# A change to a kernel

A Trainium2 kernel in raw Bass for eight cores. Each change is traced through the code before it is run; then its result is given, and at the end why.

## The inputs

From the reference program:

~~~python
kernel_name = 'mk_cond_resid_d1_seqx_r2_7c2c72'
_drawn_inputs = setup_inputs
def setup_inputs(seed: int=0):
    np.random.seed(seed)
    _w = jnp.asarray
    def _rec_inputs():
        import jax
        import jax.numpy as jnp
        _rk = jax.random.key(seed)
        x = 7.22e-05 + 1 * jax.random.normal(jax.random.fold_in(_rk, 1), (32, 512, 512), jnp.float32)
        _lenS = 512 - jax.random.randint(jax.random.fold_in(_rk, 7), (32,), 0, max(1, 512 // 4) + 1, jnp.int32)
        _lenS2 = 512 - jax.random.randint(jax.random.fold_in(_rk, 8), (32,), 0, max(1, 512 // 4) + 1, jnp.int32)
        cond_512 = 0.0061147 + 1.02565 * jax.random.normal(jax.random.fold_in(_rk, 11), (32, 256), jnp.float32)
        return (x, cond_512)
    x, cond_512 = _rec_inputs()
    def _L0_cond_setup():
        import jax, jax.numpy as jnp
        import numpy as np
        import math
        HEAD_NUM = 16
        EPS = 1e-08
        def modulated_linear(x, s, aff_w, aff_b, w, b):
            style = s @ aff_w.T + aff_b
            w_mod = w[None, :, :] * style[:, None, :]
            demod = jax.lax.rsqrt(jnp.sum(w_mod * w_mod, axis=2) + EPS)
            w_mod = w_mod * demod[:, :, None]
            return jnp.einsum('bni,boi->bno', x, w_mod) + b
        key = jax.random.key(seed)
        ks = jax.random.split(key, 6)
        B, N, F, S = (8, 512, 512, 256)
        return {'x': jax.random.normal(ks[0], (B, N, F), dtype=jnp.float32), 's': jax.random.normal(ks[1], (B, S), dtype=jnp.float32), 'k_aff_w': jax.random.normal(ks[2], (F, S), dtype=jnp.float32) * 0.02, 'k_aff_b': jnp.ones((F,), dtype=jnp.float32), 'k_w': jax.random.normal(ks[3], (F, F), dtype=jnp.float32) * 0.02, 'k_b': jnp.zeros((F,), dtype=jnp.float32), 'o_aff_w': jax.random.normal(ks[4], (F, S), dtype=jnp.float32) * 0.02, 'o_aff_b': jnp.ones((F,), dtype=jnp.float32), 'o_w': jax.random.normal(ks[5], (F, F), dtype=jnp.float32) * 0.02, 'o_b': jnp.zeros((F,), dtype=jnp.float32)}
    _L0_cond_all = _L0_cond_setup()
    _L0_cond_in = {k: v for k, v in _L0_cond_all.items() if k in ('k_aff_w', 'k_aff_b', 'k_w', 'k_b', 'o_aff_w', 'o_aff_b', 'o_w', 'o_b')}
    del _L0_cond_all
    return {'x': x, 'cond_512': cond_512, 'L0_cond_k_aff_w': _L0_cond_in['k_aff_w'], 'L0_cond_k_aff_b': _L0_cond_in['k_aff_b'], 'L0_cond_k_w': _L0_cond_in['k_w'], 'L0_cond_k_b': _L0_cond_in['k_b'], 'L0_cond_o_aff_w': _L0_cond_in['o_aff_w'], 'L0_cond_o_aff_b': _L0_cond_in['o_aff_b'], 'L0_cond_o_w': _L0_cond_in['o_w'], 'L0_cond_o_b': _L0_cond_in['o_b']}
def setup_inputs(seed=0):
    import zlib
    import numpy as np
    out = dict(_drawn_inputs(seed))
    spreads = {'L0_cond_k_aff_b': (1.0, 0.2),
     'L0_cond_k_b': (0.0, 0.1),
     'L0_cond_o_aff_b': (1.0, 0.2),
     'L0_cond_o_b': (0.0, 0.1)}
    factors = {}
    for name, (base, spread) in spreads.items():
        noise = np.random.default_rng([zlib.crc32(name.encode()), seed]).standard_normal(out[name].shape)
        drawn = base * np.exp(spread * noise) if base else spread * noise
        out[name] = jnp.asarray(drawn.astype(out[name].dtype))
    for name, factor in factors.items():
        out[name] = (out[name] * factor).astype(out[name].dtype)
    return out
~~~

## The kernel

This version passes the check below.

~~~python
from contextlib import ExitStack
import concourse.bass as bass
from concourse import mybir
from concourse.alu_op_type import AluOpType as ALU
F32 = mybir.dt.float32
F32R = mybir.dt.float32r
ACT = mybir.ActivationFunctionType
AX_X = mybir.AxisListType.X
P = 128
CORES = 8
B = 32 // CORES
N, F, S = 512, 512, 256
H, D = 16, 32
C = F // P
SC = S // P
HC = H // C
G = N // P
Q = 4
QT = P // Q
PAIRS = QT // 2
OCT = QT // 8
BLK = 2 * H
NQ = B * Q
SCALE = float(D) ** -0.5
EPS = 1e-8
DMA = 16
AFF_BK, AFF_BO, BIAS_O, BIAS_KO = (C * n for n in range(4))
BIAS_K = 4 * C
COND = BIAS_K + H
PAIR_MASK = COND + SC * 32
PART = PAIR_MASK + 2
IDENT = PART + B
CONSTS = IDENT + P
HALF = P // 2
ITEMS = [("k", b, c, None) for b in range(B) for c in range(C)]
ITEMS += [("o", b, c, None) for b in range(B - 1) for c in range(C)]
ITEMS += [("o", B - 1, c, half) for half in range(2) for c in range(C)]
FIRST_O = B * C
LAST_O = FIRST_O + (B - 1) * C
ROUNDS = NQ // 2
FILLS = [[8, 9], [10, 11], [12, 13], [14, 15], [16, 17], [18, 19], [20, 21], [22, 23]]
AFTER = FILLS[-1][-1] + 1
SPLITS = {3: ("o", 0), 5: ("o", 1), 7: ("o", 2)}
HEADS = {0: [4, 5, 6, 7], 2: [8, 9], 3: [10, 11], 4: [12, 13], 5: [14, 15]}
BIASES = {3: 0, 4: 1, 6: 2}
AV_FIRST = (4, 6)
def in_other_bank(p):
    return 2 <= p < C or p >= AFTER and (p - AFTER) % 4 >= 2
def in_front(p):
    return max((o for o in range(p) if (in_other_bank(o), o % 2) == (in_other_bank(p), p % 2)), default=None)
def splits_in_front(kind, b):
    return b - 1 if kind == "k" else B - 1 + b
def place_of(c, hh):
    return C * hh + c
def build(nc, x, consts_in, turn_in, k_aff_t, k_w_t, o_aff_t, o_w_t, out):
    x_v = x.rearrange("b (c p) n -> b c p n", p=P)
    out_v = out.rearrange("b (c p) n -> b c p n", p=P)
    wk_v = k_w_t.rearrange("(c p) o -> c p o", p=P)
    with ExitStack() as ctx:
        def sb(name, shape, dtype=F32):
            return ctx.enter_context(nc.sbuf_tensor(name, shape, dtype))
        consts = sb("consts", [P, CONSTS])
        to_group = sb("to_group", [P, HC, P])
        wk = sb("wk", [P, 2, C, F], F32R)
        wo = sb("wo", [P, 2, C, F], F32R)
        style = sb("style", [P, 2, C, B])
        style_sq = sb("style_sq", [P, 2, C, 32])
        var_k = sb("var_k", [P, C, B])
        root_of_k = sb("root_of_k", [P, H, B])
        demod_k = sb("demod_k", [P, H, B])
        root_of_ko = sb("root_of_ko", [P, C, B])
        demod_ko = sb("demod_ko", [P, C, B])
        var_o = sb("var_o", [P, C, B])
        root_of_o = sb("root_of_o", [P, C, B])
        demod_o = sb("demod_o", [P, C, B])
        small = sb("small", [P, 1])
        xs = sb("xs", [P, B, C, N])
        split = sb("split", [P, 2, 2, C, N], F32R)
        ks = sb("ks", [P, G, C, P])
        kt_in = sb("kt_in", [P, H, P])
        kt = sb("kt", [P, P, H])
        kd = sb("kd", [P, G, 2 * PAIRS, BLK])
        vs = sb("vs", [P, Q * OCT, P])
        ex = sb("ex", [P, 2, 512])
        mx = sb("mx", [P, 2, 32])
        inv = sb("inv", [P, 2, 32])
        weights = sb("weights", [P, 2, 2, 512])
        pt = sb("pt", [P, 2, G, OCT, P])
        ot = sb("ot", [P, 2, H, P])
        oc = sb("oc", [P, G, C, P])
        aff_o = sb("aff_o", [P, SC, F])
        rows_o = sb("rows_o", [P, F])
        prob, turned = weights[:, 0, :, :], weights[:, 1, :, :]
        wk_t = ks[:, :, :, :].rearrange("p g c t -> p g (c t)")
        wk_of = kt_in[:, :, :].rearrange("p h t -> p (h t)").rearrange("p (c f) -> p c f", c=C)
        wk_sq = ot[:, 0, :, :].rearrange("p h t -> p (h t)").rearrange("p (c f) -> p c f", c=C)
        wo_sq = ot[:, 1, :, :].rearrange("p h t -> p (h t)").rearrange("p (c f) -> p c f", c=C)
        wo_t = oc[:, :, :, :].rearrange("p g c t -> p g (c t)")
        aff_k = vs[:, :, :].rearrange("p u f -> p (u f)")[:, 0:SC * F].rearrange("p (k f) -> p k f", k=SC)
        ot_last = ot[:, (B - 1) % 2, :, :].rearrange("p h t -> p (h t)").rearrange("p (s h t) -> p s h t", s=2, h=H)
        oc_last = oc[:, :, :, :].rearrange("p g c t -> p (g c t)").rearrange("p (s g c t) -> p s g c t", s=2, g=G, c=C)
        ident = consts[:, IDENT:IDENT + P]
        cond = consts[:, COND:COND + SC * 32].rearrange("p (k b) -> p k b", k=SC)
        part = consts[:, PART:PART + B]
        pair_mask = consts[:, PAIR_MASK:PAIR_MASK + 2]
        names = """
            consts_loaded turn_loaded aff_o_loaded wo_loaded zeroed
            style_k_ps style_o_ps var_k_ps turned_k_ps var_o_ps wk_squared wo_squared wk_hi wk_lo wo_hi wo_lo
            padded parts_ps parts_out factors_k factors_ko factors_o root_k root_ko root_o split_hi split_lo proj_ps
            wk_act half_ps kt_act kt_dve oc_act proj_out kt_ready kd_landed s_ps v_ps
            max_ready shifted exp_ready sum_ready inv_ready inv_masked
            prob_ready turned pt_act pt_dve pt_pool vs_ready av_ps ot_ready x3_biased x_biased o_out stored""".split()
        s = {name: ctx.enter_context(nc.semaphore(name)) for name in names}
        def sems(name, count):
            return [ctx.enter_context(nc.semaphore(f"{name}{n}")) for n in range(count)]
        aff_k_loaded = sems("aff_k_loaded", 2)
        wk_loaded = sems("wk_loaded", C)
        x0_loaded = sems("x0_loaded", C)
        x_loaded = sems("x_loaded", B)
        kt_landed = sems("kt_landed", B)
        kt_pool = sems("kt_pool", B)
        oc_landed = sems("oc_landed", B + 1)
        oc_pool = sems("oc_pool", B + 1)
        def bank_pair(name):
            return ctx.enter_context(nc.psum_tensor(name, [P, 2, 512], F32))
        ps_p = bank_pair("ps_p")
        ps_s = bank_pair("ps_s")
        ps_v = bank_pair("ps_v")
        ps_a = bank_pair("ps_a")
        REGROUP = [(hh, g) for g in range(G) for hh in range(HC)]
        LAST_OF_SP = [REGROUP[0::3], REGROUP[0::2]]
        LAST_OF_ACT = REGROUP[1::3]
        LAST_OF_POOL = [REGROUP[2::3], REGROUP[1::2]]
        def by_group(tile):
            return tile.rearrange("p (g t) -> p g t", g=G)
        def half_of(tile, half):
            return by_group(tile)[:, :, HALF * half:HALF * half + HALF]
        def k_rows(b):
            return oc if b == 2 else ks
        OF_POOL = REGROUP[4::2]
        OF_SP = [hg for hg in REGROUP if hg not in OF_POOL]
        K_SP, K_POOL = REGROUP[0::2], REGROUP[1::2]
        def kt_dma(eng, b, hh, g):
            dst = kt_in[32 * g:32 * g + 32, C * hh:C * hh + C, :]
            return eng.dma_start(dst, k_rows(b)[32 * hh:32 * hh + 32, g, :, :])
        def kd_dma(eng, r, g):
            rows, k = slice(32 * g, 32 * g + 32), 2 * r % Q
            return eng.dma_start(kd[rows, g, :, :].rearrange("p n f -> p (n f)"),
                                 kt[rows, QT * k:QT * k + 2 * QT, :].rearrange("p t h -> p (t h)"))
        def oc_dma(eng, b, hh, g):
            return eng.dma_start(oc[32 * hh:32 * hh + 32, g, :, :], ot[32 * g:32 * g + 32, b % 2, HC * hh:HC * hh + HC, :])
        def oc_last_dma(eng, half, hh, g):
            return eng.dma_start(oc_last[32 * hh:32 * hh + 32, half, g, :, :],
                                 ot_last[32 * g:32 * g + 32, half, HC * hh:HC * hh + HC, :])
        def operand(kind, b, i, half):
            if kind == "k":
                return xs[:, b, i, :]
            return oc[:, :, i, :] if half is None else oc_last[:, half, :, i, :]
        def bank_of(p):
            return (ps_a if in_other_bank(p) else ps_p)[:, p % 2, :]
        def late_bank(p):
            return (ps_v if p < 2 else ps_s)[:, p % 2, :]
        block = ctx.enter_context(nc.Block())
        @block.sync
        def _(sp):
            def load():
                affine = k_aff_t.rearrange("(k p) i -> p k i", p=P)
                sp.dma_start(aff_k[:, :, 0:F // 2], affine[:, :, 0:F // 2]).then_inc(aff_k_loaded[0], DMA)
                sp.dma_start(consts[:, :], consts_in).then_inc(s["consts_loaded"], DMA)
                for c in range(2):
                    sp.dma_start(wk_t[:, c, :], wk_v[c]).then_inc(wk_loaded[c], DMA)
                    sp.dma_start(xs[:, 0, c, :], x_v[0, c]).then_inc(x0_loaded[c], DMA)
                sp.dma_start(aff_k[:, :, F // 2:F], affine[:, :, F // 2:F]).then_inc(aff_k_loaded[1], DMA)
                for c in range(2, C):
                    sp.dma_start(wk_t[:, c, :], wk_v[c]).then_inc(wk_loaded[c], DMA)
                for c in range(2, C):
                    sp.dma_start(xs[:, 0, c, :], x_v[0, c]).then_inc(x0_loaded[c], DMA)
                sp.dma_start(to_group[:, :, :], turn_in).then_inc(s["turn_loaded"], DMA)
                sp.dma_start(xs[:, 1, :, :], x_v[1].rearrange("c p n -> p c n")).then_inc(x_loaded[1], DMA)
                sp.dma_start(wo_t[:, :, :], o_w_t.rearrange("(c p) o -> p c o", p=P)).then_inc(s["wo_loaded"], DMA)
                sp.dma_start(aff_o[:, :, :], o_aff_t.rearrange("(k p) i -> p k i", p=P)).then_inc(s["aff_o_loaded"], DMA)
            def load_x(b):
                sp.dma_start(xs[:, b, :, :], x_v[b].rearrange("c p n -> p c n")).then_inc(x_loaded[b], DMA)
            def regroup_k(b, part):
                sp.wait_ge(s["proj_out"], C * b)
                if b > 1:
                    sp.wait_ge(s["kt_ready"], Q * (b - 1))
                for hh, g in K_SP[4 * part:4 * part + 4]:
                    kt_dma(sp, b, hh, g).then_inc(kt_landed[b], DMA)
            def diagonal(r):
                if r < 2:
                    sp.wait_ge(s["kt_dve"], C)
                else:
                    sp.wait_ge(s["kt_ready"], 2 * r - 2)
                if r == 0:
                    sp.wait_ge(s["zeroed"], 1)
                else:
                    sp.wait_ge(s["s_ps"], 2 * r)
                for g in range(G):
                    kd_dma(sp, r, g).then_inc(s["kd_landed"], DMA)
            def regroup_out(b, part):
                sp.wait_ge(s["ot_ready"], Q * b + Q)
                if b == 0:
                    sp.wait_ge(kt_landed[2], len(K_SP) * DMA)
                    sp.wait_ge(kt_pool[2], len(K_POOL) * DMA)
                else:
                    sp.wait_ge(s["split_lo"], C * (B - 1 + b))
                for hh, g in OF_SP[part]:
                    oc_dma(sp, b, hh, g).then_inc(oc_landed[b], DMA)
            def regroup_last(half):
                sp.wait_ge(s["ot_ready"], NQ - 2 + 2 * half)
                if half == 0:
                    sp.wait_ge(s["split_lo"], C * (2 * B - 2))
                for hh, g in LAST_OF_SP[half]:
                    oc_last_dma(sp, half, hh, g).then_inc(oc_landed[B - 1 + half], DMA)
            def store(b, c):
                done = C * b + c + 1 if b < B - 1 else C * B + c + 1
                sp.wait_ge(s["o_out"], done)
                sp.dma_start(out_v[b, c], xs[:, b, c, :]).then_inc(s["stored"], DMA)
            load()
            sp.wait_ge(s["proj_ps"], C)
            load_x(2)
            diagonal(0)
            load_x(3)
            diagonal(1)
            for part in range(2):
                regroup_k(1, part)
            diagonal(2)
            regroup_k(2, 0)
            diagonal(3)
            regroup_k(2, 1)
            regroup_out(0, slice(0, 4))
            diagonal(4)
            regroup_out(0, slice(4, 10))
            diagonal(5)
            for part in range(2):
                regroup_k(3, part)
            regroup_out(1, slice(0, 5))
            diagonal(6)
            regroup_out(1, slice(5, 10))
            diagonal(7)
            for c in range(C):
                store(0, c)
            regroup_out(2, slice(0, 10))
            for c in range(2):
                store(1, c)
            regroup_last(0)
            regroup_last(1)
            for c in range(2, C):
                store(1, c)
            for b in range(2, B):
                for c in range(C):
                    store(b, c)
            sp.wait_ge(s["stored"], B * C * DMA)
        @block.tensor
        def _(pe):
            def warm_up(bank, count):
                pe.wait_ge(s["padded"], 2)
                zeros = ex[:, 0, 0:2 * P]
                for _ in range(count):
                    nc.tensor.matmul(bank[:, 0:2 * P], zeros[:, 0:P], zeros, start=True, stop=True)
            def style_k(bank, half):
                if half == 0:
                    pe.wait_ge(s["consts_loaded"], DMA)
                pe.wait_ge(aff_k_loaded[half], DMA)
                for c in range(2 * half, 2 * half + 2):
                    for k in range(SC):
                        last = nc.tensor.matmul(bank[:, B * c:B * c + B], aff_k[:, k, P * c:P * c + P],
                                                cond[:, k, 0:B], start=(k == 0), stop=(k == SC - 1))
                last.then_inc(s["style_k_ps"], 1)
            def style_o(bank):
                pe.wait_ge(s["kt_act"], C)
                pe.wait_ge(s["aff_o_loaded"], DMA)
                for c in range(C):
                    for k in range(SC):
                        last = nc.tensor.matmul(bank[:, B * c:B * c + B], aff_o[:, k, P * c:P * c + P],
                                                cond[:, k, 0:B], start=(k == 0), stop=(k == SC - 1))
                last.then_inc(s["style_o_ps"], 1)
            def partial_rows(bank, chunks, columns, rows):
                for k in range(chunks):
                    last = nc.tensor.matmul(bank[32 * k:32 * k + 32, :], columns[:, k, :], rows[:, k, :],
                                            start=True, stop=True)
                last.then_inc(s["parts_ps"], 1)
            def sum_parts(n, chunks, rows, bank, done):
                pe.wait_ge(s["parts_out"], n)
                used = slice(0, 32 * chunks)
                for c in range(C):
                    last = nc.tensor.matmul(bank[:, B * c:B * c + B], rows[used, P * c:P * c + P], part[used, :],
                                            start=True, stop=True)
                last.then_inc(s[done], 1)
            def turn_variance(bank):
                pe.wait_ge(s["turn_loaded"], DMA)
                pe.wait_ge(s["factors_k"], 5)
                for hh in range(HC):
                    last = nc.tensor.matmul(bank[:, C * B * hh:C * B * hh + C * B], to_group[:, hh, :],
                                            var_k[:, :, :].rearrange("p c b -> p (c b)"), start=True, stop=True)
                last.then_inc(s["turned_k_ps"], 1)
            def bank_free(p):
                o = in_front(p)
                if p in (AFTER + 2, AFTER + 3):
                    pe.wait_ge(s["ot_ready"], NQ - 2 + p % 2 + 1)
                elif o < C:
                    pe.wait_ge(s["kt_act"], o + 1)
                elif o < FIRST_O:
                    pe.wait_ge(s["proj_out"], o - C + 1)
                else:
                    pe.wait_ge(s["o_out"], o - FIRST_O + 1)
            def first_keys(p, half):
                bank = bank_of(p) if half == 0 else late_bank(p)
                for hh in range(HC):
                    for i in range(2 * half, 2 * half + 2):
                        if p == 0 and hh == 0:
                            pe.wait_ge(s["wk_act"], i + 1)
                            pe.wait_ge(x0_loaded[i], DMA)
                        for g in range(G):
                            last = nc.tensor.matmul(bank[32 * g:32 * g + 32, P * hh:P * hh + P],
                                                    wk_of[:, i, P * p + D * hh:P * p + D * hh + D],
                                                    xs[:, 0, i, P * g:P * g + P], start=(i % 2 == 0), stop=(i % 2 == 1))
                last.then_inc(s["half_ps" if half == 0 else "proj_ps"], 1)
            def projection(p):
                kind, b, c, half = ITEMS[p]
                w, w_lo = (wk, s["wk_lo"]) if kind == "k" else (wo, s["wo_lo"])
                n = splits_in_front(kind, b)
                bank = bank_of(p)
                if half is not None:
                    bank = bank[:, 0:G * HALF]
                operands = C * n + (C if half else 0)
                bank_free(p)
                for i in range(C):
                    if c == 0:
                        pe.wait_ge(s["split_lo"], operands + i + 1)
                        if n in (0, B - 1):
                            pe.wait_ge(w_lo, i + 1)
                    for a, d in ((0, 0), (0, 1), (1, 0)):
                        moving = split[:, n % 2, d, i, :]
                        if half is not None:
                            moving = half_of(moving, half)
                        last = nc.tensor.matmul(bank, w[:, a, i, P * c:P * c + P], moving,
                                                start=(i == 0 and a == d), stop=(i == C - 1 and a == 1))
                last.then_inc(s["proj_ps"], 1)
            def scores(q):
                k = q % Q
                pe.wait_ge(s["kd_landed"], (q // 2 + 1) * G * DMA)
                if q >= 2:
                    pe.wait_ge(s["shifted"], q - 1)
                for u in range(OCT):
                    for pair in range(4):
                        tok = QT * k + 8 * u + 2 * pair
                        last = nc.tensor.matmul(
                            ps_s[32 * pair:32 * pair + 32, q % 2, P * u:P * u + P],
                            kt[:, tok:tok + 2, :].rearrange("p t h -> p (t h)"),
                            kd[:, :, PAIRS * (q % 2) + 4 * u + pair, :], start=True, stop=True)
                last.then_inc(s["s_ps"], 1)
            def values(q):
                k = q % Q
                if q >= 2:
                    pe.wait_ge(s["vs_ready"], q - 1)
                for u in range(OCT):
                    tok = QT * k + 8 * u
                    last = nc.tensor.transpose(ps_v[:, q % 2, P * u:P * u + P],
                                               kt[:, tok:tok + 8, :].rearrange("p t h -> p (t h)"), ident)
                last.then_inc(s["v_ps"], 1)
            def attention(q):
                k = q % Q
                pe.wait_ge(s["vs_ready"], q + 1)
                pe.wait_ge(s["pt_act"], q + 1)
                pe.wait_ge(s["pt_dve"], q + 1)
                pe.wait_ge(s["pt_pool"], q + 1)
                if q >= 2:
                    pe.wait_ge(s["ot_ready"], q - 1)
                elif q == 0:
                    pe.wait_ge(s["factors_o"], 3)
                for u in range(OCT):
                    for g in range(G):
                        last = nc.tensor.matmul(ps_a[32 * g:32 * g + 32, q % 2, P * u:P * u + P],
                                                vs[:, OCT * k + u, 32 * g:32 * g + 32], pt[:, q % 2, g, u, :],
                                                start=True, stop=True)
                last.then_inc(s["av_ps"], 1)
            warm_up(ps_s[:, 1, :], 4)
            style_k(ps_v[:, 0, :], 0)
            warm_up(ps_s[:, 1, :], 9)
            first_keys(0, 0)
            style_k(ps_v[:, 0, :], 1)
            first_keys(1, 0)
            pe.wait_ge(s["factors_k"], 4)
            pe.wait_ge(s["wk_squared"], C)
            partial_rows(ps_v[:, 1, :], C, style_sq[:, 0, :, :], wk_sq)
            first_keys(2, 0)
            sum_parts(1, C, ex[:, 0, :], ps_s[:, 0, :], "var_k_ps")
            first_keys(3, 0)
            turn_variance(ps_s[:, 1, :])
            first_keys(0, 1)
            first_keys(1, 1)
            first_keys(2, 1)
            pe.wait_ge(s["factors_k"], 9)
            first_keys(3, 1)
            style_o(ps_a[:, 0, :])
            projection(C)
            projection(C + 1)
            pe.wait_ge(s["factors_o"], 2)
            pe.wait_ge(s["wo_squared"], C)
            partial_rows(ps_a[:, 1, :], C, style_sq[:, 1, :, :], wo_sq)
            projection(C + 2)
            sum_parts(2, C, rows_o[:, :], ps_a[:, 0, :], "var_o_ps")
            projection(C + 3)
            for r in range(ROUNDS):
                scores(2 * r)
                scores(2 * r + 1)
                values(2 * r)
                values(2 * r + 1)
                if r in AV_FIRST:
                    attention(2 * r - 2)
                    attention(2 * r - 1)
                projection(FILLS[r][0])
                if r > 0 and r not in AV_FIRST:
                    attention(2 * r - 2)
                    attention(2 * r - 1)
                for p in FILLS[r][1:]:
                    projection(p)
            attention(NQ - 2)
            attention(NQ - 1)
            for p in range(AFTER, len(ITEMS)):
                projection(p)
        @block.scalar
        def _(act):
            def weight_high(w, w_t, i, done):
                nc.scalar.activation(w[:, 0, i, :], w_t[:, i, :], ACT.Copy).then_inc(s[done], 1)
            def scale_wk(i):
                act.wait_ge(wk_loaded[i], DMA)
                act.wait_ge(s["factors_k"], 1 + i // 2 * 2)
                nc.scalar.activation(wk_of[:, i, :], wk_t[:, i, :], ACT.Copy,
                                     scale=style[:, 0, i, 0:1]).then_inc(s["wk_act"], 1)
            def split_high(kind, b, i, half=None):
                dst = split[:, splits_in_front(kind, b) % 2, 0, i, :]
                if kind == "o":
                    dst = by_group(dst) if half is None else half_of(dst, half)
                nc.scalar.activation(dst, operand(kind, b, i, half), ACT.Copy,
                                     scale=style[:, "ko".index(kind), i, b:b + 1]).then_inc(s["split_hi"], 1)
            def slot_free(kind, b):
                n = splits_in_front(kind, b)
                if n >= 2:
                    act.wait_ge(s["proj_ps"], C * n)
            def split_x(b, i):
                if i == 0:
                    slot_free("k", b)
                    act.wait_ge(x_loaded[b], DMA)
                split_high("k", b, i)
            def split_out(b, i):
                if i == 0:
                    slot_free("o", b)
                    act.wait_ge(oc_landed[b], len(OF_SP) * DMA)
                    act.wait_ge(oc_pool[b], len(OF_POOL) * DMA)
                split_high("o", b, i)
            def split_last_out(half):
                b = B - 1
                if half == 0:
                    slot_free("o", b)
                act.wait_ge(oc_landed[b + half], len(LAST_OF_SP[half]) * DMA)
                act.wait_ge(oc_pool[B - 1 + half], len(LAST_OF_POOL[half]) * DMA)
                if half == 0:
                    act.wait_ge(s["oc_act"], len(LAST_OF_ACT) * DMA)
                for i in range(C):
                    split_high("o", b, i, half)
            def first_keys_out(p):
                _, b, c, _ = ITEMS[p]
                act.wait_ge(s["half_ps"], p + 1)
                for hh in range(HC):
                    n = place_of(c, hh)
                    last = nc.scalar.activation(kt[:, :, n], bank_of(p)[:, P * hh:P * hh + P], ACT.Identity,
                                                bias=consts[:, BIAS_K + n:BIAS_K + n + 1],
                                                scale=demod_k[:, n, b:b + 1])
                last.then_inc(s["kt_act"], 1)
            def regroup_last():
                act.wait_ge(s["ot_ready"], NQ - 2)
                act.wait_ge(s["split_lo"], C * (2 * B - 2))
                for hh, g in LAST_OF_ACT:
                    oc_last_dma(act, 0, hh, g).then_inc(s["oc_act"], DMA)
            def project_out(p):
                _, b, c, _ = ITEMS[p]
                act.wait_ge(s["proj_ps"], p + 1)
                if p == C:
                    act.wait_ge(s["wk_lo"], C)
                    act.wait_ge(s["wk_squared"], C)
                elif b == 2 and c == 0:
                    act.wait_ge(s["wo_lo"], C)
                    act.wait_ge(s["wo_squared"], C)
                elif b == 3 and c == 0:
                    act.wait_ge(kt_landed[1], len(K_SP) * DMA)
                    act.wait_ge(kt_pool[1], len(K_POOL) * DMA)
                nc.scalar.activation(k_rows(b)[:, :, c, :], by_group(bank_of(p)), ACT.Identity,
                                     bias=consts[:, BIAS_KO + c:BIAS_KO + c + 1],
                                     scale=demod_ko[:, c, b:b + 1]).then_inc(s["proj_out"], 1)
            def add_bias(b, c):
                rows = xs[:, b, c, :]
                if b == 0:
                    act.wait_ge(s["proj_ps"], C)
                else:
                    act.wait_ge(s["split_lo"], C * b)
                nc.scalar.activation(rows, rows, ACT.Identity,
                                     bias=consts[:, BIAS_O + c:BIAS_O + c + 1]).then_inc(s["x_biased"], 1)
            def load_sqrt():
                act.wait_ge(s["padded"], 1)
                nc.scalar.activation(small[:, :], small[:, :], ACT.Sqrt)
            def load_exp():
                nc.scalar.activation(small[:, :], consts[:, BIAS_O:BIAS_O + 1], ACT.Exp)
            def parts_out(n, bank, rows):
                act.wait_ge(s["parts_ps"], n)
                nc.scalar.activation(rows, bank, ACT.Copy).then_inc(s["parts_out"], 1)
            def exps(q):
                act.wait_ge(s["shifted"], q + 1)
                nc.scalar.activation(ex[:, q % 2, :], ex[:, q % 2, :], ACT.Exp, scale=SCALE).then_inc(s["exp_ready"], 1)
            def spread(q):
                act.wait_ge(s["turned"], q + 1)
                if q == 0:
                    act.wait_ge(s["zeroed"], 2)
                if q >= 2:
                    act.wait_ge(s["av_ps"], q - 1)
                for pair in range(2):
                    rows = slice(32 * pair, 32 * pair + 32)
                    last = nc.scalar.activation(
                        pt[rows, q % 2, :, :, 32 * pair:32 * pair + 32].rearrange("p g u f -> p u g f"),
                        turned[rows, q % 2, :].rearrange("p (u g f) -> p u g f", u=OCT, g=G), ACT.Copy)
                last.then_inc(s["pt_act"], 1)
            def values_out(q):
                k = q % Q
                act.wait_ge(s["v_ps"], q + 1)
                if q >= Q:
                    act.wait_ge(s["av_ps"], q - Q + 1)
                nc.scalar.activation(vs[:, OCT * k:OCT * k + OCT, :],
                                     ps_v[:, q % 2, :].rearrange("p (u f) -> p u f", u=OCT),
                                     ACT.Copy).then_inc(s["vs_ready"], 1)
            def attention_out(q):
                b, k = divmod(q, Q)
                act.wait_ge(s["av_ps"], q + 1)
                if k == 0 and b >= 2:
                    act.wait_ge(oc_landed[b - 2], len(OF_SP) * DMA)
                    act.wait_ge(oc_pool[b - 2], len(OF_POOL) * DMA)
                if b < B - 1:
                    dst = ot[:, b % 2, :, QT * k:QT * k + QT]
                else:
                    dst = ot_last[:, k // 2, :, QT * (k % 2):QT * (k % 2) + QT]
                nc.scalar.activation(dst,
                                     ps_a[:, q % 2, :].rearrange("p (t h) -> p h t", h=H),
                                     ACT.Copy).then_inc(s["ot_ready"], 1)
            load_sqrt()
            act.wait_ge(s["consts_loaded"], DMA)
            for i in range(C):
                scale_wk(i)
            parts_out(1, ps_v[:, 1, :], ex[:, 0, :])
            for i in range(C):
                weight_high(wk, wk_t, i, "wk_hi")
            for i in range(2):
                split_x(1, i)
            act.wait_ge(s["turned_k_ps"], 1)
            nc.scalar.activation(root_of_k[:, :, :].rearrange("p h b -> p (h b)"), ps_s[:, 1, 0:H * B],
                                 ACT.Sqrt).then_inc(s["root_k"], 1)
            act.wait_ge(s["factors_k"], 5)
            nc.scalar.activation(root_of_ko[:, :, :], var_k[:, :, :], ACT.Sqrt).then_inc(s["root_ko"], 1)
            for i in range(2, C):
                split_x(1, i)
            act.wait_ge(s["factors_k"], 9)
            for p in range(C):
                first_keys_out(p)
            act.wait_ge(s["wo_loaded"], DMA)
            act.wait_ge(s["factors_ko"], 4)
            project_out(C)
            for i in range(2):
                split_x(2, i)
            project_out(C + 1)
            parts_out(2, ps_a[:, 1, :], rows_o[:, :])
            for i in range(2, C):
                split_x(2, i)
            for i in range(C):
                weight_high(wo, wo_t, i, "wo_hi")
            project_out(C + 2)
            act.wait_ge(s["factors_o"], 3)
            nc.scalar.activation(root_of_o[:, :, :], var_o[:, :, :], ACT.Sqrt).then_inc(s["root_o"], 1)
            load_exp()
            project_out(C + 3)
            for r in range(ROUNDS):
                q0, q1 = 2 * r, 2 * r + 1
                if r == 0:
                    for i in range(2):
                        split_x(B - 1, i)
                exps(q0)
                exps(q1)
                values_out(q0)
                values_out(q1)
                if r == 0:
                    for i in range(2, C):
                        split_x(B - 1, i)
                if FILLS[r][0] < FIRST_O:
                    project_out(FILLS[r][0])
                if r > 0:
                    attention_out(q0 - 2)
                    attention_out(q1 - 2)
                if r in BIASES:
                    for c in range(C if r == 3 else 2):
                        add_bias(BIASES[r], c)
                if FILLS[r][1] < FIRST_O:
                    project_out(FILLS[r][1])
                spread(q0)
                spread(q1)
                if r in BIASES and r != 3:
                    for c in range(2, C):
                        add_bias(BIASES[r], c)
                if r in SPLITS:
                    for i in range(C):
                        split_out(SPLITS[r][1], i)
            attention_out(NQ - 2)
            attention_out(NQ - 1)
            regroup_last()
            split_last_out(0)
            split_last_out(1)
        @block.vector
        def _(dve):
            def weight_low(w, w_t, i, high, done):
                dve.wait_ge(s[high], i + 1)
                nc.vector.tensor_tensor(w[:, 1, i, :], w_t[:, i, :], w[:, 0, i, :].bitcast(F32),
                                        ALU.subtract).then_inc(s[done], 1)
            def split_low(kind, b, i, half=None):
                n = splits_in_front(kind, b)
                high, low = split[:, n % 2, 0, i, :], split[:, n % 2, 1, i, :]
                if kind == "o":
                    high, low = (by_group(t) if half is None else half_of(t, half) for t in (high, low))
                dve.wait_ge(s["split_hi"], C * n + (C if half else 0) + i + 1)
                nc.vector.scalar_tensor_tensor(out=low, in0=operand(kind, b, i, half),
                                               scalar=style[:, "ko".index(kind), i, b:b + 1], in1=high.bitcast(F32),
                                               op0=ALU.mult, op1=ALU.subtract).then_inc(s["split_lo"], 1)
            def styles(m, bank, chunks, done, n):
                bias = consts[:, (AFF_BK, AFF_BO)[m]:(AFF_BK, AFF_BO)[m] + C]
                cols = slice(B * chunks.start, B * chunks.stop)
                nc.vector.tensor_tensor(style[:, m, chunks, :], bank[:, cols].rearrange("p (c b) -> p c b", b=B),
                                        bias[:, chunks].unsqueeze(2).to_broadcast([P, chunks.stop - chunks.start, B]),
                                        ALU.add).then_inc(s[done], 1)
                dve.wait_ge(s[done], n)
                nc.vector.tensor_tensor(style_sq[:, m, chunks, 0:B], style[:, m, chunks, :], style[:, m, chunks, :],
                                        ALU.mult).then_inc(s[done], 1)
            def add_eps(var, bank, ready, done):
                dve.wait_ge(s[ready], 1)
                nc.vector.tensor_scalar(var, bank[:, 0:C * B].rearrange("p (c b) -> p c b", c=C),
                                        EPS, None, ALU.add).then_inc(s[done], 1)
            def inverse_root(var, tmp, res, root, done, n):
                dve.wait_ge(s[root], 1)
                nc.vector.reciprocal(res, tmp).then_inc(s[done], 1)
                dve.wait_ge(s[done], n + 1)
                nc.vector.tensor_tensor(tmp, res, res, ALU.mult).then_inc(s[done], 1)
                dve.wait_ge(s[done], n + 2)
                nc.vector.scalar_tensor_tensor(out=tmp, in0=tmp, scalar=-0.5, in1=var,
                                               op0=ALU.mult, op1=ALU.mult).then_inc(s[done], 1)
                dve.wait_ge(s[done], n + 3)
                nc.vector.scalar_tensor_tensor(out=res, in0=tmp, scalar=1.5, in1=res,
                                               op0=ALU.add, op1=ALU.mult).then_inc(s[done], 1)
            def first_keys_out(p):
                _, b, c, _ = ITEMS[p]
                dve.wait_ge(s["proj_ps"], p + 1)
                dve.wait_ge(s["kt_act"], p + 1)
                for hh in range(HC):
                    n = place_of(c, hh)
                    last = nc.vector.scalar_tensor_tensor(out=kt[:, :, n], in0=late_bank(p)[:, P * hh:P * hh + P],
                                                          scalar=demod_k[:, n, b:b + 1], in1=kt[:, :, n],
                                                          op0=ALU.mult, op1=ALU.add)
                last.then_inc(s["kt_dve"], 1)
            def by_token(tile):
                return tile.rearrange("p (n j) -> p n j", j=H)
            def across(columns):
                return columns.unsqueeze(2).to_broadcast([P, 32, H])
            def maxima(q):
                r = q % 2
                dve.wait_ge(s["s_ps"], q + 1)
                nc.vector.tensor_reduce(mx[:, r, :], by_token(ps_s[:, r, :]), AX_X, ALU.max).then_inc(s["max_ready"], 1)
            def shift(q):
                r = q % 2
                if q >= 2:
                    dve.wait_ge(s["prob_ready"], q - 1)
                dve.wait_ge(s["max_ready"], q + 1)
                nc.vector.tensor_tensor(by_token(ex[:, r, :]), by_token(ps_s[:, r, :]), across(mx[:, r, :]),
                                        ALU.subtract).then_inc(s["shifted"], 1)
            def sums(q):
                r = q % 2
                dve.wait_ge(s["exp_ready"], q + 1)
                nc.vector.tensor_reduce(mx[:, r, :], by_token(ex[:, r, :]), AX_X, ALU.add).then_inc(s["sum_ready"], 1)
            def inverses(q):
                r = q % 2
                dve.wait_ge(s["sum_ready"], q + 1)
                nc.vector.reciprocal(inv[:, r, :], mx[:, r, :]).then_inc(s["inv_ready"], 1)
            def mask_inverses(q):
                pairs = inv[:, q % 2, :].rearrange("p (n t) -> p n t", t=2)
                dve.wait_ge(s["inv_ready"], q + 1)
                nc.vector.tensor_tensor(pairs, pairs, pair_mask.unsqueeze(1).to_broadcast([P, 16, 2]),
                                        ALU.mult).then_inc(s["inv_masked"], 1)
            def turn(q):
                r = q % 2
                dve.wait_ge(s["prob_ready"], q + 1)
                if q >= 2:
                    dve.wait_ge(s["pt_act"], q - 1)
                    dve.wait_ge(s["pt_pool"], q - 1)
                nc.vector.transpose(turned[:, r, :], prob[:, r, :]).then_inc(s["turned"], 1)
            def spread(q):
                dve.wait_ge(s["turned"], q + 1)
                if q == 0:
                    dve.wait_ge(s["zeroed"], 2)
                if q >= 2:
                    dve.wait_ge(s["av_ps"], q - 1)
                rows = slice(32 * 2, 32 * 2 + 32)
                nc.vector.tensor_copy(
                    pt[rows, q % 2, :, :, 32 * 2:32 * 2 + 32].rearrange("p g u f -> p u g f"),
                    turned[rows, q % 2, :].rearrange("p (u g f) -> p u g f", u=OCT, g=G)).then_inc(s["pt_dve"], 1)
            def finish(p):
                _, b, c, half = ITEMS[p]
                rows = xs[:, b, c, :]
                bank = bank_of(p)
                if half is not None:
                    rows, bank = half_of(rows, half), by_group(bank[:, 0:G * HALF])
                dve.wait_ge(s["proj_ps"], p + 1)
                if b == B - 1:
                    dve.wait_ge(s["x3_biased"], c + 1)
                else:
                    dve.wait_ge(s["x_biased"], C * b + c + 1)
                nc.vector.scalar_tensor_tensor(out=rows, in0=bank, scalar=demod_o[:, c, b:b + 1], in1=rows,
                                               op0=ALU.mult, op1=ALU.add).then_inc(s["o_out"], 1)
            nc.vector.memset(small[:, :], 0.0).then_inc(s["padded"], 1)
            nc.vector.memset(ex[:, 0, 0:2 * P], 0.0).then_inc(s["padded"], 1)
            nc.vector.memset(style_sq[:, :, :, :], 0.0).then_inc(s["padded"], 1)
            dve.wait_ge(s["padded"], 3)
            dve.wait_ge(s["consts_loaded"], DMA)
            for half in range(2):
                dve.wait_ge(s["style_k_ps"], half + 1)
                styles(0, ps_v[:, 0, :], slice(2 * half, 2 * half + 2), "factors_k", 2 * half + 1)
            add_eps(var_k[:, :, :], ps_s[:, 0, :], "var_k_ps", "factors_k")
            for i in range(2):
                weight_low(wk, wk_t, i, "wk_hi", "wk_lo")
            inverse_root(ps_s[:, 1, 0:H * B].rearrange("p (h b) -> p h b", h=H), root_of_k[:, :, :], demod_k[:, :, :],
                         "root_k", "factors_k", 5)
            dve.wait_ge(s["factors_k"], 9)
            for i in range(2, C):
                weight_low(wk, wk_t, i, "wk_hi", "wk_lo")
            for i in range(C):
                split_low("k", 1, i)
            for p in range(C):
                first_keys_out(p)
            inverse_root(var_k[:, :, :], root_of_ko[:, :, :], demod_ko[:, :, :], "root_ko", "factors_ko", 0)
            dve.wait_ge(s["style_o_ps"], 1)
            styles(1, ps_a[:, 0, :], slice(0, C), "factors_o", 1)
            for i in range(C):
                split_low("k", 2, i)
            add_eps(var_o[:, :, :], ps_a[:, 0, :], "var_o_ps", "factors_o")
            for i in range(C):
                weight_low(wo, wo_t, i, "wo_hi", "wo_lo")
            inverse_root(var_o[:, :, :], root_of_o[:, :, :], demod_o[:, :, :], "root_o", "factors_o", 3)
            dve.wait_ge(s["factors_o"], 7)
            for r in range(ROUNDS):
                q0, q1 = 2 * r, 2 * r + 1
                maxima(q0)
                shift(q0)
                if r - 1 in SPLITS:
                    if FILLS[r - 1][1] >= FIRST_O:
                        finish(FILLS[r - 1][1])
                    for i in range(C):
                        split_low(*SPLITS[r - 1], i)
                maxima(q1)
                shift(q1)
                if r == 0:
                    for i in range(2):
                        split_low("k", B - 1, i)
                if r > 0 and r - 1 not in SPLITS and FILLS[r - 1][1] >= FIRST_O:
                    finish(FILLS[r - 1][1])
                sums(q0)
                inverses(q0)
                mask_inverses(q0)
                sums(q1)
                inverses(q1)
                mask_inverses(q1)
                turn(q0)
                spread(q0)
                turn(q1)
                spread(q1)
                if FILLS[r][0] >= FIRST_O:
                    finish(FILLS[r][0])
                if r == 0:
                    for i in range(2, C):
                        split_low("k", B - 1, i)
            for i in range(C):
                split_low(*SPLITS[ROUNDS - 1], i)
            for p in range(AFTER - 1, AFTER + 2):
                finish(p)
            for i in range(C):
                split_low("o", B - 1, i, 0)
            for p in range(AFTER + 2, LAST_O + 2):
                finish(p)
            for i in range(C):
                split_low("o", B - 1, i, 1)
            for p in range(LAST_O + 2, len(ITEMS)):
                finish(p)
        @block.gpsimd
        def _(pool):
            def square(w_t, w_sq, i, done):
                nc.gpsimd.tensor_tensor(w_sq[:, i, :], w_t[:, i, :], w_t[:, i, :], ALU.mult).then_inc(s[done], 1)
            def normalize(q):
                r = q % 2
                pool.wait_ge(s["inv_masked"], q + 1)
                if q >= 2:
                    pool.wait_ge(s["turned"], q - 1)
                nc.gpsimd.tensor_tensor(prob[:, r, :].rearrange("p (n j) -> p n j", j=H),
                                        ex[:, r, :].rearrange("p (n j) -> p n j", j=H),
                                        inv[:, r, :].unsqueeze(2).to_broadcast([P, 32, H]),
                                        ALU.mult).then_inc(s["prob_ready"], 1)
            def spread(q):
                pool.wait_ge(s["prob_ready"], q // 2 * 2 + 2)
                pool.wait_ge(s["turned"], q + 1)
                if q >= 2:
                    pool.wait_ge(s["av_ps"], q - 1)
                rows = slice(32 * 3, 32 * 3 + 32)
                nc.gpsimd.tensor_copy(
                    pt[rows, q % 2, :, :, 32 * 3:32 * 3 + 32].rearrange("p g u f -> p u g f"),
                    turned[rows, q % 2, :].rearrange("p (u g f) -> p u g f", u=OCT, g=G)).then_inc(s["pt_pool"], 1)
            def regroup_k(b):
                pool.wait_ge(s["proj_out"], C * b)
                if b > 1:
                    pool.wait_ge(s["kt_ready"], Q * (b - 1))
                for hh, g in K_POOL:
                    kt_dma(pool, b, hh, g).then_inc(kt_pool[b], DMA)
            def heads_together(q):
                b, k = divmod(q, Q)
                if k == 0:
                    pool.wait_ge(kt_landed[b], len(K_SP) * DMA)
                    pool.wait_ge(kt_pool[b], len(K_POOL) * DMA)
                pool.wait_ge(s["v_ps"], q - Q + 1)
                nc.gpsimd.tensor_copy(kt[:, QT * k:QT * k + QT, :],
                                      kt_in[:, :, QT * k:QT * k + QT].rearrange("p h t -> p t h")
                                      ).then_inc(s["kt_ready"], 1)
            def regroup_out(b):
                pool.wait_ge(s["ot_ready"], Q * b + Q)
                if b == 0:
                    pool.wait_ge(kt_landed[2], len(K_SP) * DMA)
                    pool.wait_ge(kt_pool[2], len(K_POOL) * DMA)
                else:
                    pool.wait_ge(s["split_lo"], C * (B - 1 + b))
                for hh, g in OF_POOL:
                    oc_dma(pool, b, hh, g).then_inc(oc_pool[b], DMA)
            def regroup_last(half):
                pool.wait_ge(s["ot_ready"], NQ - 2 + 2 * half)
                if half == 0:
                    pool.wait_ge(s["split_lo"], C * (2 * B - 2))
                for hh, g in LAST_OF_POOL[half]:
                    oc_last_dma(pool, half, hh, g).then_inc(oc_pool[B - 1 + half], DMA)
            def add_bias(b, c):
                rows = xs[:, b, c, :]
                pool.wait_ge(s["split_lo"], C * b)
                nc.gpsimd.tensor_tensor(rows, rows, consts[:, BIAS_O + c:BIAS_O + c + 1].to_broadcast([P, N]),
                                        ALU.add).then_inc(s["x3_biased"], 1)
            nc.gpsimd.memset(kd[:, :, :, :], 0.0).then_inc(s["zeroed"], 1)
            for i in range(C):
                pool.wait_ge(wk_loaded[i], DMA)
                square(wk_t, wk_sq, i, "wk_squared")
            nc.gpsimd.memset(pt[:, :, :, :, :], 0.0).then_inc(s["zeroed"], 1)
            pool.wait_ge(s["wo_loaded"], DMA)
            pool.wait_ge(s["wk_lo"], C)
            for i in range(C):
                square(wo_t, wo_sq, i, "wo_squared")
            regroup_k(1)
            for r in range(ROUNDS):
                if r > 0:
                    pool.wait_ge(s["pt_pool"], 2 * r)
                normalize(2 * r)
                normalize(2 * r + 1)
                spread(2 * r)
                spread(2 * r + 1)
                pool.wait_ge(s["pt_pool"], 2 * r + 2)
                for q in HEADS.get(r, []):
                    heads_together(q)
                if r in (1, 3):
                    regroup_k(r // 2 + 2)
                if r in (2, 4, 6):
                    regroup_out(r // 2 - 1)
            for half in range(2):
                regroup_last(half)
            for c in range(C):
                add_bias(B - 1, c)
def kernel(x, cond_512, L0_cond_k_aff_w, L0_cond_k_aff_b, L0_cond_k_w, L0_cond_k_b,
           L0_cond_o_aff_w, L0_cond_o_aff_b, L0_cond_o_w, L0_cond_o_b):
    import numpy as np
    import concourse.bacc as bacc
    from concourse.bass_utils import run_bass_kernel_spmd
    def columns(v):
        return np.asarray(v).reshape(-1, P).T
    token = np.arange(P)[:, None] % BLK // H
    pair_mask = (token == np.arange(2)[None, :]).astype(np.float32)
    part = (np.arange(P)[:, None] % 32 == np.arange(B)[None, :]).astype(np.float32)
    row = np.arange(P)[:, None]
    to_group = np.stack([(row == D * hh + np.arange(P)[None, :] % D) for hh in range(HC)], axis=1).astype(np.float32)
    bias_k = np.tile(np.asarray(L0_cond_k_b).reshape(C, HC, D).transpose(2, 1, 0).reshape(D, H), (G, 1))
    x, cond = np.asarray(x), np.asarray(cond_512)
    shared = {
        "turn": np.ascontiguousarray(to_group),
        "k_aff_t": np.ascontiguousarray(np.asarray(L0_cond_k_aff_w).T),
        "k_w_t": np.ascontiguousarray(np.asarray(L0_cond_k_w).T),
        "o_aff_t": np.ascontiguousarray(np.asarray(L0_cond_o_aff_w).T),
        "o_w_t": np.ascontiguousarray(np.asarray(L0_cond_o_w).T),
    }
    per_core = []
    for core in range(CORES):
        own = slice(B * core, B * core + B)
        cond_t = np.zeros((P, SC, 32), np.float32)
        cond_t[:, :, 0:B] = cond[own].T.reshape(SC, P, B).transpose(1, 0, 2)
        consts = np.concatenate([columns(L0_cond_k_aff_b), columns(L0_cond_o_aff_b), columns(L0_cond_o_b),
                                 columns(L0_cond_k_b), bias_k, cond_t.reshape(P, -1), pair_mask, part, np.eye(P, dtype=np.float32)], axis=1)
        per_core.append({"x": np.ascontiguousarray(x[own].transpose(0, 2, 1)),
                         "consts": np.ascontiguousarray(consts), **shared})
    nc = bacc.Bacc("TRN2", target_bir_lowering=False, num_devices=CORES)
    args = [nc.dram_tensor(f"in_{name}", a.shape, F32, kind="ExternalInput").ap() for name, a in per_core[0].items()]
    out = nc.dram_tensor("out", (B, F, N), F32, kind="ExternalOutput").ap()
    build(nc, *args, out)
    got = run_bass_kernel_spmd(nc, [{f"in_{k}": a for k, a in one.items()} for one in per_core],
                               core_ids=list(range(CORES)))
    return np.concatenate([got.results[c]["out"].transpose(0, 2, 1) for c in range(CORES)])
~~~

## The check

Each version is built for the chip and then run in the instruction-level simulator with its race detector on. The run must end, and the outputs must be finite and agree with the reference within bounds. A version can fail by a data race, a semaphore race, a deadlock, NaN or inf, wrong values, a read of memory that it has not written, or a refusal by the build. The simulator fills memory that was never written with NaN and refuses most reads of bytes that still belong to an earlier tile.

## Change 1, to the kernel above

~~~diff
--- before.py
+++ after.py
@@ -42,6 +42,8 @@
 AFTER = FILLS[-1][-1] + 1
 SPLITS = {3: ("o", 0), 5: ("o", 1), 7: ("o", 2)}
 HEADS = {0: [4, 5, 6, 7], 2: [8, 9], 3: [10, 11], 4: [12, 13], 5: [14, 15]}
+HEADS_FIRST = (0, 4)
+HEADS_DONE = {0: 2, 4: 10}
 BIASES = {3: 0, 4: 1, 6: 2}
 AV_FIRST = (4, 6)
 def in_other_bank(p):
@@ -139,7 +141,8 @@
             return oc if b == 2 else ks
         OF_POOL = REGROUP[4::2]
         OF_SP = [hg for hg in REGROUP if hg not in OF_POOL]
-        K_SP, K_POOL = REGROUP[0::2], REGROUP[1::2]
+        K_SP = REGROUP[0::3][:5]
+        K_POOL = [hg for hg in REGROUP if hg not in K_SP]
         def kt_dma(eng, b, hh, g):
             dst = kt_in[32 * g:32 * g + 32, C * hh:C * hh + C, :]
             return eng.dma_start(dst, k_rows(b)[32 * hh:32 * hh + 32, g, :, :])
@@ -229,15 +232,14 @@
             regroup_k(2, 0)
             diagonal(3)
             regroup_k(2, 1)
-            regroup_out(0, slice(0, 4))
             diagonal(4)
-            regroup_out(0, slice(4, 10))
+            regroup_out(0, slice(0, 10))
             diagonal(5)
             for part in range(2):
                 regroup_k(3, part)
-            regroup_out(1, slice(0, 5))
+            regroup_out(1, slice(0, 3))
             diagonal(6)
-            regroup_out(1, slice(5, 10))
+            regroup_out(1, slice(3, 10))
             diagonal(7)
             for c in range(C):
                 store(0, c)
@@ -394,8 +396,8 @@
             first_keys(2, 1)
             pe.wait_ge(s["factors_k"], 9)
             first_keys(3, 1)
+            projection(C)
             style_o(ps_a[:, 0, :])
-            projection(C)
             projection(C + 1)
             pe.wait_ge(s["factors_o"], 2)
             pe.wait_ge(s["wo_squared"], C)
@@ -865,9 +867,14 @@
                 normalize(2 * r)
                 normalize(2 * r + 1)
                 spread(2 * r)
+                if r in HEADS_FIRST:
+                    pool.wait_ge(s["pt_pool"], 2 * r + 1)
+                    for q in HEADS[r][:2]:
+                        heads_together(q)
+                    pool.wait_ge(s["kt_ready"], HEADS_DONE[r])
                 spread(2 * r + 1)
                 pool.wait_ge(s["pt_pool"], 2 * r + 2)
-                for q in HEADS.get(r, []):
+                for q in HEADS.get(r, [])[2 if r in HEADS_FIRST else 0:]:
                     heads_together(q)
                 if r in (1, 3):
                     regroup_k(r // 2 + 2)
~~~

### Trace

1. The hunks in order.
   - Constants: `HEADS_FIRST = (0, 4)` and `HEADS_DONE = {0: 2, 4: 10}`.
   - Split of the k regroup: `K_SP = REGROUP[0::3][:5]`, `K_POOL` the rest. It touches `kt_in`, `kt_landed`, `kt_pool`.
   - SP queue: `regroup_out(0, ...)` becomes one run after `diagonal(4)`. `regroup_out(1, ...)` becomes 3 plus 7.
   - PE: `projection(C)` moves ahead of `style_o(ps_a[:, 0, :])`. It touches `ps_p[:, 0]`, `ps_a[:, 0]`, `kt_act`, `split_lo`, `proj_ps`.
   - Pool: in rounds 0 and 4 two `heads_together` come between the two `spread` calls, with waits on `pt_pool` and `kt_ready`. It touches `kt`, `kt_in`.

2. Regroup split. REGROUP has 16 entries. `[0::3]` gives indices 0, 3, 6, 9, 12, 15, and `[:5]` drops 15, so K_SP has 5 and K_POOL has 11. Together they are 16 distinct blocks. Does the SP slicing issue all five? `K_SP[4 * part:4 * part + 4]` gives 4 for part 0 and 1 for part 1, and both parts are called for b = 1, 2, 3. Each `kt_landed[b]` reaches 80 and each `kt_pool[b]` 176.

3. Waits on those counts. `heads_together`, `project_out` (b = 3, c = 0) and both `regroup_out` functions write `len(K_SP) * DMA` and `len(K_POOL) * DMA`, so they ask 80 and 176. Every wait is for a semaphore's full total, and the Trainium skill's DMA page says that only the full count means all data landed. No literal 8 remains.

4. Source and destination of the moved blocks. Pool's DMAs read `k_rows(b)` after `proj_out` >= 4b and write `kt_in` after `kt_ready` >= 4(b-1), the same two waits as SP's. `ks` is rewritten for b = 3 only after `kt_landed[1]` and `kt_pool[1]`; `oc` is taken over by output rows only after `kt_landed[2]` and `kt_pool[2]`. Each moved block is covered by the other semaphore of the pair.

5. SP order for image 0. OF_POOL is indices 4, 6, 8, 10, 12, 14, so OF_SP has 10; `slice(0, 10)` is all. Could `diagonal(4)` now block the rows that ACT awaits in round 3? `diagonal(4)` waits `kt_ready` >= 6 and `s_ps` >= 8.
   - `kt_ready` runs 4 after round 0, 6 after round 2, 8 after round 3.
   - 6 comes from Pool's round 2, whose `heads_together(8)` needs `kt_landed[2]`. SP's fifth block goes out after `diagonal(3)`, which needs `s_ps` >= 6, that is scores(5), and `kt_ready` >= 4.
   - `s_ps` 8 is scores(7) at the head of PE's round 3, needing `shifted` >= 6 from DVE's round 2.

   None of these needs `split_out(0)`, which ends ACT's round 3. DVE's `split_low` for it comes in round 4. The later issue creates no cycle.

6. SP order for image 1. The slices 0:3 and 3:10 give 10. The second part lies behind `diagonal(6)`: `kt_ready` >= 10 and `s_ps` >= 12. scores(11) is at the head of round 5, and `split_out(1)` ends ACT's round 5. The first part needs `ot_ready` >= 8 (ACT round 4) and `split_lo` >= 16 (DVE round 4). `diagonal(6)` itself feeds scores(12) in round 6, so nothing it needs lies beyond round 5.

7. `projection(C)` first: p = 4, k, b = 1, c = 0. `in_other_bank(4)` is false, so the bank is `ps_p[:, 0]`. `in_front(4)` is 0, so `bank_free` waits `kt_act` >= 1. Formerly `style_o`'s wait for 4 stood in front. Is 1 enough? `ps_p[:, 0]` held only the first half of p = 0, read by ACT's `first_keys_out(0)`, four activations with the increment on the last. The Trainium skill says ScalarE's queue is strict FIFO, so that increment covers the four reads. DVE's counterpart reads `late_bank(p)`, in `ps_v` and `ps_s`, not this bank. ACT's next reads are `ps_p[:, 1]` and `ps_a`, other banks.

8. Its operands. With c = 0 and n = 0 the loop waits `split_lo` >= i+1 and `wk_lo` >= i+1. Each low part was made after a DVE wait on `split_hi` or `wk_hi`, so the high parts are ordered too. DVE issues all four `split_low("k", 1, i)` before `first_keys_out`, and ACT its four `split_x(1, i)` before its own; neither awaits `style_o_ps`. That semaphore is met by DVE only after the first keys, so moving `style_o` back one place makes no loop.

9. Did anything lean on the old order? `style_o` overwrites `ps_a[:, 0]`, bank of p = 2, and keeps `kt_act` >= 4. `partial_rows` into `ps_a[:, 1]`, bank of p = 3, follows `style_o`. `projection(C + 1)` also follows it. `proj_ps` goes 4 to 5 after `first_keys(3, 1)` as before; ACT's `project_out(C)` comes after its own first keys and itself waits for `wk_lo` and `wk_squared`, so its write to `ks` is not earlier than these allow.

10. Pool round 0. After `spread(0)` the wait `pt_pool` >= 1 is met by that spread. `heads_together(4)` needs `kt_landed[1]` 80, `kt_pool[1]` 176, `v_ps` >= 1; number 5 needs `v_ps` >= 2. Can these arrive while `spread(1)` is unissued? SP passes `diagonal(1)` on `s_ps` >= 2, then issues the blocks on `proj_out` >= 4, which ACT reached before its rounds. values(0) and values(1) have no wait of their own. No dependence on `pt_pool` 2 appears. Then `kt_ready` >= 2 equals the two increments.

11. Overwriting `kt` earlier. Head 4 writes tokens 0 to 31, head 5 tokens 32 to 63. Their readers are scores(0), scores(1), values and `diagonal(0)`. PE matmuls complete in program order by the Trainium skill, so `v_ps` 1 covers scores(0), scores(1) and values(0); `v_ps` 2 adds values(1). scores(0) had awaited `kd_landed` 64. `diagonal(1)` reads tokens 64 to 127, disjoint. Heads 6 and 7 remain after `spread(1)`, with `v_ps` 3 and 4; PE reaches values(2) and (3) before `attention(0)`.

12. Round 4. `pt_pool` >= 9 matches nine spreads. Heads 12 and 13 raise `kt_ready` from 8 to 10, equal to `HEADS_DONE[4]`. They need `kt_landed[3]`: SP's blocks follow `diagonal(5)`, which wants `kt_ready` >= 8 and `s_ps` >= 10 (scores(9), needing `shifted` >= 8). `v_ps` 9 and 10 come before round 4's attention. `[2:]` leaves nothing to repeat, while round 0 leaves 6 and 7. Middle round 2 takes slice 0 and keeps 8 and 9.

13. Pool's cores are not ordered by program order, as the Trainium skill warns. The new neighbours, a spread (`turned` to `pt`) and a head (`kt_in` to `kt`), share no bytes, and explicit waits separate the groups anyway. Both run SBUF to SBUF, legal for GpSimd.

14. Weighing. No count mismatches, no cycle and no unordered pair was found. The riskiest new access is `projection(C)` writing `ps_p[:, 0]` on `kt_act` >= 1, closed by `pe.wait_ge(s["kt_act"], o + 1)`; the early `kt` write is closed by `pool.wait_ge(s["v_ps"], q - Q + 1)`. The forecast is that the version passes.

Verdict before the run: it passes the check (chance of passing: 92 in 100).

### Result

The version passed the check.

## Why change 1 passed

A near version failed with a data race:

~~~text
RaceCondition: Serialization hazard (Pool instruction with Q7 core 0 reading SBUF partitions 96-111 then Pool instruction with Q7 core 6 reading SBUF partitions 96-111): the earlier instruction is Pool instruction #29 and engine Pool is only synchronized with Pool instructions through #28 when the current instruction issues; two Q7 cores both reading, or both writing, the same 16 SBUF partitions at the same time can corrupt data and hang the Pool engine (seen on trn2 hardware). Make the Pool engine wait for the earlier instruction's completion before it issues the current one.
Earlier instruction:
[cut]
~~~

From that version to this one:

~~~diff
--- before.py
+++ after.py
@@ -44,4 +44,5 @@
 HEADS = {0: [4, 5, 6, 7], 2: [8, 9], 3: [10, 11], 4: [12, 13], 5: [14, 15]}
 HEADS_FIRST = (0, 4)
+HEADS_DONE = {0: 2, 4: 10}
 BIASES = {3: 0, 4: 1, 6: 2}
 AV_FIRST = (4, 6)
@@ -396,6 +397,6 @@
             pe.wait_ge(s["factors_k"], 9)
             first_keys(3, 1)
+            projection(C)
             style_o(ps_a[:, 0, :])
-            projection(C)
             projection(C + 1)
             pe.wait_ge(s["factors_o"], 2)
@@ -868,6 +869,8 @@
                 spread(2 * r)
                 if r in HEADS_FIRST:
+                    pool.wait_ge(s["pt_pool"], 2 * r + 1)
                     for q in HEADS[r][:2]:
                         heads_together(q)
+                    pool.wait_ge(s["kt_ready"], HEADS_DONE[r])
                 spread(2 * r + 1)
                 pool.wait_ge(s["pt_pool"], 2 * r + 2)
~~~

The fragile place is Pool's rounds 0 and 4, where two full-height `heads_together` copies now sit between two `spread` copies that start at partition 96. Q7 cores are counted from the operand's start partition, so in `spread` core 0 takes partitions 96-111, while in `heads_together`, which starts at 0, core 6 takes them. Program order on Pool does not keep those cores apart, although the two copies share no bytes.

The near version issued `heads_together` straight after `spread(2 * r)`. Its message, core 0 and then core 6 both reading 96-111, fits exactly that order. The listing is cut, but the code names the pair: on Pool only `spread` starts at partition 96, and the only full-height copy that could follow a `spread` without a wait on `pt_pool` is `heads_together`. The move of `projection(C)` in the same diff is on PE and does not touch this pair. The deciding rule, that the earlier instruction must complete first, comes from the message.

`pool.wait_ge(s["pt_pool"], 2 * r + 1)` supplies it: the value is 1 in round 0 and 9 in round 4, met only once `spread(2 * r)` has finished. On the way back, `pool.wait_ge(s["kt_ready"], HEADS_DONE[r])` holds `spread(2 * r + 1)`. Its value is 2 in round 0 and 4 + 2 + 2 + 2 = 10 in round 4, the full count of heads issued by then. No run shown here lacks only this second wait. The remaining heads of round 0 stay behind the older wait for `2 * r + 2`.

The trace in hindsight. The forecast was right. Steps 10 and 12 did the deciding work: the waits of 1 and 9 on `pt_pool`, and of 2 and 10 on `kt_ready`, recount correctly and can be met. Step 13 reached the right place with an incomplete reason. It rests on the neighbours sharing "no bytes" and treats the waits as holding "anyway"; the hazard needs only two different cores both reading, or both writing, one group of 16 partitions, so the wait on `pt_pool` is what removes the reported fault, and the wait on `kt_ready` closes the same pair in the other order. Step 14 accordingly did not rank the Pool pair as the riskiest place. The pass settles the open question of a cycle in the simulator; it settles nothing about a chip.

To carry over. When a Pool instruction is moved between others whose operands start at a different partition, map the Q7 cores from each start partition, and check for a completion wait on both sides even where the instructions share no bytes.
